# A change to a kernel

A Trainium2 kernel in raw Bass. Each change is traced through the code before it is run; then its result is given, and at the end why.

## The inputs

From the reference program:

~~~python
kernel_name = 'mk_prb_d1_jaxref_r8_664e59'
_drawn_inputs = setup_inputs
def setup_inputs(seed: int=0):
    np.random.seed(seed)
    _w = jnp.asarray
    def _L0_attn_setup():
        import jax, jax.numpy as jnp
        import numpy as np
        ALPHA = 0.99
        EMBED_DIM = 128
        SEQ_LEN = 256
        BATCH = 4
        key = jax.random.key(seed)
        k1, k2, k3 = jax.random.split(key, 3)
        x = jax.random.normal(k1, (BATCH, SEQ_LEN, EMBED_DIM), dtype=jnp.float32)
        scale = 1.0 / np.sqrt(EMBED_DIM)
        W_qkv = jax.random.uniform(k2, (3 * EMBED_DIM, EMBED_DIM), dtype=jnp.float32, minval=-scale, maxval=scale)
        b_qkv = jax.random.uniform(k3, (3 * EMBED_DIM,), dtype=jnp.float32, minval=-scale, maxval=scale)
        return {'x': x, 'W_qkv': W_qkv, 'b_qkv': b_qkv}
    _L0_attn_in = _L0_attn_setup()
    def _L0_ffn_setup():
        import jax, jax.numpy as jnp
        import numpy as np
        B, K, D = (128, 32, 128)
        E = 32
        H = int(D * 0.25)
        def _rsqrt_uniform(key, shape, d):
            bound = d ** (-0.5)
            return jax.random.uniform(key, shape, jnp.float32, -bound, bound)
        key = jax.random.key(seed)
        ks = jax.random.split(key, 7)
        return {'x': jax.random.normal(ks[0], (B, K, D), jnp.float32), 'router_w': _rsqrt_uniform(ks[1], (E, D), D), 'router_b': _rsqrt_uniform(ks[2], (E,), D), 'weights1': _rsqrt_uniform(ks[3], (E, D, H), H), 'bias1': _rsqrt_uniform(ks[4], (E, H), H), 'weights2': _rsqrt_uniform(ks[5], (E, H, D), D), 'bias2': _rsqrt_uniform(ks[6], (E, D), D)}
    _L0_ffn_in = _L0_ffn_setup()
    _d = {'L0_attn_x': _L0_attn_in['x'], 'L0_attn_W_qkv': _L0_attn_in['W_qkv'], 'L0_attn_b_qkv': _L0_attn_in['b_qkv'], 'L0_ffn_router_w': _L0_ffn_in['router_w'], 'L0_ffn_router_b': _L0_ffn_in['router_b'], 'L0_ffn_weights1': _L0_ffn_in['weights1'], 'L0_ffn_bias1': _L0_ffn_in['bias1'], 'L0_ffn_weights2': _L0_ffn_in['weights2'], 'L0_ffn_bias2': _L0_ffn_in['bias2']}
    _x0 = _d['L0_attn_x']
    _d['L0_attn_x'] = jax.random.normal(jax.random.fold_in(jax.random.key(seed), 1), (8, 256, 128), dtype=_x0.dtype)
    del _x0
    return _d
def setup_inputs(seed=0):
    import zlib
    import numpy as np
    out = dict(_drawn_inputs(seed))
    spreads = {}
    factors = {'L0_ffn_bias1': 8.0, 'L0_ffn_bias2': 3.534}
    for name, (base, spread) in spreads.items():
        noise = np.random.default_rng([zlib.crc32(name.encode()), seed]).standard_normal(out[name].shape)
        drawn = base * np.exp(spread * noise) if base else spread * noise
        out[name] = jnp.asarray(drawn.astype(out[name].dtype))
    for name, factor in factors.items():
        out[name] = (out[name] * factor).astype(out[name].dtype)
    return out
~~~

## The kernel

This version passes the check below.

~~~python
from contextlib import ExitStack
import numpy as np
import concourse.bass as bass
from concourse import mybir
F32 = mybir.dt.float32
F32R = mybir.dt.float32r
BF16 = mybir.dt.bfloat16
ALU = mybir.AluOpType
ACT = mybir.ActivationFunctionType
AX = mybir.AxisListType
P = 128
D = 128
SEQ = 256
BATCH = 8
TOK = BATCH * SEQ
GT = 512
NG = TOK // GT
NT = GT // P
NS = GT // SEQ
E = 32
H = 32
EB = P // H
NB = E // EB
VW = D + E + 1
ALPHA = 0.99
EPS = 1e-5
WARM = 9
QUAD = 4
RP = QUAD
RH = NB
Q = QUAD
BR = 2 * E
HT = NT // 2
W1_ENDS = (QUAD, QUAD + 2, NB)
W2_ENDS = (QUAD, NB)
OFF = float(2.0 ** 120)
LOWEST = float(np.finfo(np.float32).min)
A_ID = 0
A_Q = A_ID + P
A_BQ = A_Q + D
A_BK = A_BQ + 1
A_K = A_BK + 1
A_ROW = A_K + D
A_W = A_ROW + VW
L_ROW = 0
L_DESC = L_ROW + VW
L_GATE = L_DESC + E
L_B2 = L_GATE + E // QUAD
L_B1 = L_B2 + D
L_UNIT = L_B1 + H
L_W = L_UNIT + NB
S_G = 0
S_W = S_G + D
S_U = S_W + 1
S_C = S_U + 1 + D
def decay_mask():
    j, i = np.arange(P)[:, None], np.arange(SEQ)[None, :]
    decay = np.float32(ALPHA) ** np.maximum(i - j, 0).astype(np.float32)
    return np.where(i >= j, decay / np.float32(np.sqrt(D)), 0).astype(np.float32)
def expert_gates():
    row, col = np.arange(P)[:, None], np.arange(E // QUAD)[None, :]
    own = (col // EB * QUAD + row // E) * EB + col % EB
    return np.where(row % E == own, OFF, -OFF).astype(np.float32)
def wait(eng, sem, value):
    if value > 0:
        eng.wait_ge(sem, value)
def build(nc, x_d, xT_d, early_d, late_d, w1_d, w2_d, mask_d, out_d):
    with ExitStack() as ctx:
        def sb(name, shape, dt=F32):
            return ctx.enter_context(nc.sbuf_tensor(name, shape, dt))
        def ps(name, shape=(P, GT), dt=F32):
            return ctx.enter_context(nc.psum_tensor(name, list(shape), dt))
        def sem(name):
            return ctx.enter_context(nc.semaphore(name))
        early = sb("early", [P, A_W])
        late = sb("late", [P, L_W])
        mask = sb("mask", [P, SEQ])
        ident_bf = sb("ident_bf", [P, P], BF16)
        w1 = sb("w1", [P, E * H])
        w1_hi = sb("w1_hi", [P, E * H], F32R)
        w1_lo = sb("w1_lo", [P, E * H], F32R)
        w2 = sb("w2", [P, NB * D])
        w2_hi = sb("w2_hi", [P, NB * D], F32R)
        w2_lo = sb("w2_lo", [P, NB * D], F32R)
        row_w = early[:, A_ROW:A_W]
        row_b = late[:, L_ROW:L_DESC]
        g_hi = sb("g_hi", [P, D], F32R)
        g_lo = sb("g_lo", [P, D], F32R)
        u_col = sb("u_col", [P, 1])
        lean_b = sb("lean_b", [P, 1])
        bqk = sb("bqk", [P, 1])
        ones = sb("ones", [P, P])
        minus_half = sb("minus_half", [P, NT])
        warm = sb("warm", [P, 1])
        b2_parts = sb("b2_parts", [P, D], F32R)
        b1_hi = sb("b1_hi", [P, H], F32R)
        gate = sb("gate", [P, NB // QUAD, EB, H], F32R)
        unit_hi = sb("unit_hi", [P, NB], F32R)
        unit_rest = sb("unit_rest", [P, NB, 2], F32R)
        rest_out = sb("rest_out", [P, 1])
        rest_back = sb("rest_back", [P, 1])
        x = sb("x", [P, TOK])
        xT_hi = sb("xT_hi", [P, TOK], F32R)
        xT_lo = sb("xT_lo", [P, TOK], F32R)
        route = sb("route", [P, TOK], F32R)
        x_byT = sb("x_byT", [P, TOK])
        attT = sb("attT", [P, TOK])
        outT = sb("outT", [P, TOK])
        stats = sb("stats", [P, NT, 6])
        mv = sb("mv", [P, NT, 2])
        var_eps = sb("var_eps", [P, NT])
        rstd = sb("rstd", [P, NT])
        xn = sb("xn", [P, NT, D])
        xT = [sb(f"xT{i}", [P, NT, P]) for i in range(2)]
        v = [sb(f"v{i}", [P, NT, D]) for i in range(2)]
        v_hi = [sb(f"v_hi{i}", [P, NS, D], F32R) for i in range(2)]
        v_lo = [sb(f"v_lo{i}", [P, NS, D], F32R) for i in range(2)]
        logits = sb("logits", [P, NT, E])
        lean = sb("lean", [P, NT])
        keyT = sb("keyT", [P, NT, P])
        keyT_hi = sb("keyT_hi", [P, NS, P], F32R)
        keyT_lo = sb("keyT_lo", [P, NS, P], F32R)
        top = sb("top", [P, NT])
        is_top = sb("is_top", [P, NT, E])
        rank = sb("rank", [P, NT, E])
        top_rank = sb("top_rank", [P, NT])
        onehot = sb("onehot", [P, NT, Q, E], BF16)
        sc0 = sb("sc0", [P, NS, SEQ])
        sc0_hi = sb("sc0_hi", [P, NS, SEQ], F32R)
        sc0_lo = sb("sc0_lo", [P, NS, SEQ], F32R)
        sc1 = sb("sc1", [P, NS, P])
        hid_hi = sb("hid_hi", [P, RH, GT], F32R)
        hid_lo = sb("hid_lo", [P, RH, GT], F32R)
        ps_hid = [ps(f"ps_hid{i}") for i in range(RP)]
        ps_y = ps("ps_y")
        ps_t = ps("ps_t")
        ps_a = ps("ps_a")
        ps_b = ps("ps_b")
        x0_in, xrest_in, xT_in = [sem(name) for name in ("x0_in", "xrest_in", "xT_in")]
        early_in, late_in, mask_in = [sem(name) for name in ("early_in", "late_in", "mask_in")]
        w1_in, w2_in = [sem(name) for name in ("w1_in", "w2_in")]
        out_stored = sem("out_stored")
        ones_ready, half_set, bqk_ready, setup_mm, rowb_ready = [
            sem(name) for name in ("ones_ready", "half_set", "bqk_ready", "setup_mm", "rowb_ready")]
        warm_done = sem("warm_done")
        g_hi_ready, g_lo_ready, roww_ready, u_ready, ident_ready = [
            sem(name) for name in ("g_hi_ready", "g_lo_ready", "roww_ready", "u_ready", "ident_ready")]
        w1_hi_ready, w1_lo_ready, w2_hi_ready, w2_lo_ready = [
            sem(name) for name in ("w1_hi_ready", "w1_lo_ready", "w2_hi_ready", "w2_lo_ready")]
        b2_hi_ready, b2_ready, b1_ready, gate_ready, unit_ready, rest_mm, rest_ready = [
            sem(name) for name in ("b2_hi_ready", "b2_ready", "b1_ready", "gate_ready", "unit_ready",
                                   "rest_mm", "rest_ready")]
        stats_step, eps_ready, rstd_ready, xn_ready = [
            sem(name) for name in ("stats_step", "eps_ready", "rstd_ready", "xn_ready")]
        xT_mm, xT_ready, xT_late_ready, xT_hi_ready, xT_lo_ready = [
            sem(name) for name in ("xT_mm", "xT_ready", "xT_late_ready", "xT_hi_ready", "xT_lo_ready")]
        rows_mm, lean_ready, v_ready, v_hi_ready, v_lo_ready = [
            sem(name) for name in ("rows_mm", "lean_ready", "v_ready", "v_hi_ready", "v_lo_ready")]
        key_mm, key_ready, key_hi_ready, key_lo_ready = [
            sem(name) for name in ("key_mm", "key_ready", "key_hi_ready", "key_lo_ready")]
        argmax_step, onehot_ready, route_mm, route_ready = [
            sem(name) for name in ("argmax_step", "onehot_ready", "route_mm", "route_ready")]
        sc_mm, sc_ready, sc_hi_ready, sc_lo_ready = [
            sem(name) for name in ("sc_mm", "sc_ready", "sc_hi_ready", "sc_lo_ready")]
        att_mm, att_ready, out_ready, half_mm, half_ready = [
            sem(name) for name in ("att_mm", "att_ready", "out_ready", "half_mm", "half_ready")]
        hid_mm, hid_hi_ready, hid_lo_ready, hid_used = [
            sem(name) for name in ("hid_mm", "hid_hi_ready", "hid_lo_ready", "hid_used")]
        last = NG - 1
        def cols(t, n):
            return t[:, bass.ts(n, GT)]
        def half(t, h):
            return t[:, last * GT + h * GT // 2:last * GT + (h + 1) * GT // 2]
        def last_y(h):
            return (ps_y, ps_a)[h][:, 0:GT // 2]
        def first(h):
            return slice(h * GT // 2, (h + 1) * GT // 2)
        xk_first = [ps_t[:, 0:GT // 2], ps_y[:, 0:GT // 2]]
        set_up, set_up_late = ps_hid[QUAD - 1], ps_hid[QUAD - 2]
        def hid_bank(k):
            return ps_hid[k % RP][:]
        def route_bank(n):
            return ps_y if n == 0 else ps_t
        def piece_of(ends, piece):
            return slice((0, *ends)[piece] * P, ends[piece] * P)
        def pieces_for(ends, b):
            return 1 + sum(b >= end for end in ends)
        block = ctx.enter_context(nc.Block())
        @block.sync
        def _(sp):
            sp.dma_start(x[:, 0:GT], x_d[:, 0:GT]).then_inc(x0_in, 16)
            sp.wait_ge(x0_in, 16)
            sp.dma_start(w1[:], w1_d).then_inc(w1_in, 16)
            sp.dma_start(late[:], late_d).then_inc(late_in, 16)
            sp.dma_start(w2[:], w2_d).then_inc(w2_in, 16)
            sp.dma_start(mask[:], mask_d).then_inc(mask_in, 16)
            sp.dma_start(x[:, GT:], x_d[:, GT:]).then_inc(xrest_in, 16)
            sp.dma_start(x_byT[:], xT_d).then_inc(xT_in, 16)
            for n in range(last):
                sp.wait_ge(out_ready, n + 1)
                sp.dma_start(cols(out_d, n), cols(outT, n)).then_inc(out_stored, 16)
            for h in range(2):
                sp.wait_ge(half_ready, h + 1)
                sp.dma_start(half(out_d, h), half(outT, h)).then_inc(out_stored, 16)
            sp.wait_ge(out_stored, 16 * (NG + 1))
        @block.gpsimd
        def _(pool):
            pool.memset(ones[:], 1.0).then_inc(ones_ready, 1)
            pool.memset(minus_half[:], -0.5).then_inc(half_set, 1)
            def norm_scale(n):
                wait(pool, eps_ready, n + 2)
                pool.tensor_tensor(rstd[:], var_eps[:], minus_half[:], ALU.pow).then_inc(rstd_ready, 1)
            def norm_scale_first(h):
                tiles = slice(h * HT, (h + 1) * HT)
                wait(pool, eps_ready, h + 1)
                pool.tensor_tensor(rstd[:, tiles], var_eps[:, tiles], minus_half[:, tiles],
                                   ALU.pow).then_inc(rstd_ready, 1)
            def split_values(n):
                wait(pool, v_hi_ready, n + 1)
                wait(pool, att_mm, n - 1)
                pool.tensor_tensor(v_lo[n % 2][:], v[n % 2][:, 0:NT:2, :], v_hi[n % 2][:].bitcast(F32),
                                   ALU.subtract).then_inc(v_lo_ready, 1)
            def split_keys(n):
                wait(pool, key_hi_ready, n + 1)
                wait(pool, sc_mm, n)
                pool.tensor_tensor(keyT_lo[:], keyT[:, 0:NT:2, :], keyT_hi[:].bitcast(F32),
                                   ALU.subtract).then_inc(key_lo_ready, 1)
            def split_scores(n):
                wait(pool, sc_hi_ready, n + 1)
                wait(pool, att_mm, n)
                pool.tensor_tensor(sc0_lo[:], sc0[:], sc0_hi[:].bitcast(F32),
                                   ALU.subtract).then_inc(sc_lo_ready, 1)
            def split_w1(piece):
                w = piece_of(W1_ENDS, piece)
                wait(pool, w1_hi_ready, min(piece, 1) + 1)
                pool.tensor_tensor(w1_lo[:, w], w1[:, w], w1_hi[:, w].bitcast(F32),
                                   ALU.subtract).then_inc(w1_lo_ready, 1)
            def split_w2(piece):
                w = piece_of(W2_ENDS, piece)
                wait(pool, w2_hi_ready, piece + 1)
                pool.tensor_tensor(w2_lo[:, w], w2[:, w], w2_hi[:, w].bitcast(F32),
                                   ALU.subtract).then_inc(w2_lo_ready, 1)
            pool.wait_ge(half_set, 1)
            norm_scale_first(0)
            norm_scale_first(1)
            split_w1(0)
            pool.wait_ge(gate_ready, 1)
            split_keys(0)
            split_w1(1)
            split_w1(2)
            norm_scale(1)
            pool.wait_ge(xn_ready, 2 * NT)
            split_w2(0)
            split_values(0)
            split_scores(0)
            split_w2(1)
            norm_scale(2)
            split_values(1)
            split_keys(1)
            for g in range(1, NG):
                split_scores(g)
                if g + 2 < NG:
                    norm_scale(g + 2)
                if g < last:
                    split_values(g + 1)
                    split_keys(g + 1)
        @block.scalar
        def _(act):
            def hidden_hi(g, b):
                k = g * NB + b
                wait(act, hid_mm, k + 1)
                wait(act, hid_used, k + 1 - RH)
                act.activation(hid_hi[:, b, :], hid_bank(k), ACT.Relu).then_inc(hid_hi_ready, 1)
            def evacuate_x(n):
                wait(act, xT_mm, n + 2)
                act.activation(xT[n % 2][:], ps_t[:], ACT.Copy).then_inc(xT_ready, 1)
                act.activation(cols(xT_hi, n), ps_t[:], ACT.Copy).then_inc(xT_hi_ready, 1)
            def value_hi(n):
                wait(act, v_ready, 2 * n + 2)
                wait(act, att_mm, n - 1)
                act.activation(v_hi[n % 2][:], v[n % 2][:, 0:NT:2, :], ACT.Copy).then_inc(v_hi_ready, 1)
            def evacuate_keys(n):
                wait(act, key_mm, n + 1)
                wait(act, sc_mm, n)
                wait(act, key_lo_ready, n)
                act.activation(keyT[:], ps_t[:], ACT.Identity, bias=u_col[:]).then_inc(key_ready, 1)
                act.activation(keyT_hi[:], ps_t[:].rearrange("p (t k) -> p t k", t=NT)[:, 0:NT:2, :],
                               ACT.Identity, bias=u_col[:]).then_inc(key_hi_ready, 1)
            def evacuate_route(n):
                wait(act, route_mm, n + 1)
                act.activation(cols(route, n), route_bank(n)[:], ACT.Copy).then_inc(route_ready, 1)
            def scores_hi(n):
                wait(act, sc_ready, n + 1)
                wait(act, att_mm, n)
                act.activation(sc0_hi[:], sc0[:], ACT.Copy).then_inc(sc_hi_ready, 1)
            act.wait_ge(ones_ready, 1)
            act.activation(warm[:], ones[:, 0:1], ACT.Relu).then_inc(warm_done, 1)
            act.wait_ge(warm_done, 1)
            act.dma_start(early[:], early_d).then_inc(early_in, 16)
            act.wait_ge(setup_mm, 1)
            act.activation(row_w[:, D + E:VW], set_up[:, S_W:S_U], ACT.Copy).then_inc(roww_ready, 1)
            act.activation(u_col[:], set_up[:, S_U:S_U + 1], ACT.Copy).then_inc(u_ready, 1)
            act.activation(g_hi[:], set_up[:, 0:D], ACT.Copy).then_inc(g_hi_ready, 1)
            act.wait_ge(xT_mm, 1)
            act.activation(xT[0][:, 0:HT, :], xk_first[0], ACT.Copy).then_inc(xT_ready, 1)
            act.activation(xT_hi[:, first(0)], xk_first[0], ACT.Copy).then_inc(xT_hi_ready, 1)
            act.wait_ge(w1_in, 16)
            w1_early, w1_rest = slice(0, W1_ENDS[0] * P), slice(W1_ENDS[0] * P, E * H)
            act.activation(w1_hi[:, w1_early], w1[:, w1_early], ACT.Copy).then_inc(w1_hi_ready, 1)
            act.wait_ge(xT_late_ready, 1)
            act.activation(xT_hi[:, first(1)], xk_first[1], ACT.Copy).then_inc(xT_hi_ready, 1)
            act.wait_ge(setup_mm, 2)
            act.activation(lean_b[:], set_up_late[:, 0:1], ACT.Copy).then_inc(rowb_ready, 1)
            act.wait_ge(late_in, 16)
            act.activation(b1_hi[:], late[:, L_B1:L_UNIT], ACT.Copy).then_inc(b1_ready, 1)
            act.activation(unit_hi[:], late[:, L_UNIT:L_W], ACT.Copy).then_inc(b1_ready, 1)
            act.activation(b2_parts[:], late[:, L_B2:L_B1], ACT.Copy).then_inc(b2_hi_ready, 1)
            act.activation(w1_hi[:, w1_rest], w1[:, w1_rest], ACT.Copy).then_inc(w1_hi_ready, 1)
            act.wait_ge(u_ready, 1)
            evacuate_keys(0)
            evacuate_route(0)
            act.wait_ge(w2_in, 16)
            w2_early, w2_late = slice(0, W2_ENDS[0] * D), slice(W2_ENDS[0] * D, NB * D)
            act.activation(w2_hi[:, w2_early], w2[:, w2_early], ACT.Copy).then_inc(w2_hi_ready, 1)
            for g in range(NG):
                n = g + 1
                for b in range(QUAD):
                    hidden_hi(g, b)
                if g == 0:
                    act.activation(w2_hi[:, w2_late], w2[:, w2_late], ACT.Copy).then_inc(w2_hi_ready, 1)
                    value_hi(0)
                    act.wait_ge(rest_mm, 1)
                    act.activation(rest_out[:], ps_t[:, 0:1], ACT.Copy).then_inc(rest_ready, 1)
                    act.activation(rest_back[:], ps_t[:, 0:1], ACT.Copy, scale=-1.0).then_inc(rest_ready, 1)
                    scores_hi(0)
                if g < last:
                    evacuate_x(n)
                if g > 0:
                    scores_hi(g)
                for b in range(QUAD, NB):
                    hidden_hi(g, b)
                if g < last:
                    evacuate_route(n)
                    value_hi(n)
                    evacuate_keys(n)
        @block.vector
        def _(dve):
            def hidden_lo(g, b):
                k = g * NB + b
                wait(dve, hid_hi_ready, k + 1)
                dve.scalar_tensor_tensor(hid_lo[:, b, :], hid_bank(k), unit_rest[:, b, 0:1].bitcast(F32),
                                         hid_hi[:, b, :].bitcast(F32), ALU.max, ALU.subtract).then_inc(hid_lo_ready, 1)
            def norm_sums(n):
                for t in range(NT):
                    part = dve.bn_stats(stats[:, t, :], x[:, n * GT + t * P:n * GT + (t + 1) * P])
                part.then_inc(stats_step, 1)
            def norm_moments(n):
                wait(dve, stats_step, 2 * n + 3)
                for t in range(NT):
                    part = dve.bn_aggr(mv[:, t, :], stats[:, t, :])
                part.then_inc(stats_step, 1)
                wait(dve, stats_step, 2 * n + 4)
                wait(dve, rstd_ready, n + 1)
                dve.tensor_scalar(var_eps[:], mv[:, :, 1], EPS, None, ALU.add).then_inc(eps_ready, 1)
            def norm_stats_first(h):
                tiles = range(h * HT, (h + 1) * HT)
                for t in tiles:
                    part = dve.bn_stats(stats[:, t, :], x[:, t * P:(t + 1) * P])
                part.then_inc(stats_step, 1)
                wait(dve, stats_step, 2 * h + 1)
                for t in tiles:
                    part = dve.bn_aggr(mv[:, t, :], stats[:, t, :])
                part.then_inc(stats_step, 1)
                wait(dve, stats_step, 2 * h + 2)
                dve.tensor_scalar(var_eps[:, tiles.start:tiles.stop], mv[:, tiles.start:tiles.stop, 1], EPS, None,
                                  ALU.add).then_inc(eps_ready, 1)
            def norm_apply(n, tiles=range(NT)):
                wait(dve, rstd_ready, n + 2 if tiles.start == 0 and n > 0 else tiles.stop // HT)
                wait(dve, xT_mm, n + 1 if n > 0 else 0)
                for t in tiles:
                    dve.tensor_scalar(xn[:, t, :], x[:, n * GT + t * P:n * GT + (t + 1) * P],
                                      mv[:, t, 0:1], rstd[:, t:t + 1], ALU.subtract,
                                      ALU.mult).then_inc(xn_ready, 1)
            def split_x(n):
                wait(dve, xT_hi_ready, n + 2)
                dve.tensor_tensor(cols(xT_lo, n), ps_t[:], cols(xT_hi, n).bitcast(F32),
                                  ALU.subtract).then_inc(xT_lo_ready, 1)
            def evacuate_leanings(n):
                wait(dve, rows_mm, 2 * n + 2)
                for k, bank in enumerate((ps_a, ps_b)):
                    dve.tensor_tensor(lean[:, 2 * k:2 * k + 2],
                                      bank[:].rearrange("p (t c) -> p t c", t=2)[:, :, D + E],
                                      lean_b[:].broadcast_to([P, 2]), ALU.add).then_inc(lean_ready, 1)
            def build_gate():
                shape = [P, E // QUAD, H]
                dve.tensor_tensor(gate[:].rearrange("p q e h -> p (q e) h"),
                                  b1_hi[:].bitcast(F32).unsqueeze(1).broadcast_to(shape),
                                  late[:, L_GATE:L_B2].unsqueeze(2).broadcast_to(shape),
                                  ALU.min).then_inc(gate_ready, 1)
            def evacuate_values(n):
                wait(dve, rows_mm, 2 * n + 2)
                wait(dve, att_mm, n - 1)
                wait(dve, v_lo_ready, n - 1)
                for k, bank in enumerate((ps_a, ps_b)):
                    dve.tensor_tensor(v[n % 2][:, 2 * k:2 * k + 2, :],
                                      bank[:].rearrange("p (t c) -> p t c", t=2)[:, :, 0:D],
                                      row_b[:, 0:D].unsqueeze(1).broadcast_to([P, 2, D]),
                                      ALU.add).then_inc(v_ready, 1)
            def top_logits(n, k):
                wait(dve, rows_mm, 2 * n + k + 1)
                for t in (2 * k, 2 * k + 1):
                    bank = (ps_a, ps_b)[k]
                    c = (t % 2) * SEQ + D
                    part = dve.tensor_tensor_reduce(logits[:, t, :], bank[:, c:c + E], row_b[:, D:D + E], 1.0,
                                                    LOWEST, ALU.add, ALU.max, top[:, t:t + 1])
                if k == 1:
                    part.then_inc(argmax_step, 1)
            def rank_top(n):
                wait(dve, argmax_step, 4 * n + 1)
                dve.tensor_tensor(is_top[:], logits[:], top[:].unsqueeze(2).broadcast_to([P, NT, E]),
                                  ALU.is_equal).then_inc(argmax_step, 1)
                wait(dve, argmax_step, 4 * n + 2)
                dve.tensor_tensor(rank[:], is_top[:],
                                  late[:, L_DESC:L_GATE].unsqueeze(1).broadcast_to([P, NT, E]),
                                  ALU.mult).then_inc(argmax_step, 1)
                wait(dve, argmax_step, 4 * n + 3)
                dve.tensor_reduce(top_rank[:], rank[:], AX.X, ALU.max).then_inc(argmax_step, 1)
                wait(dve, argmax_step, 4 * n + 4)
                wait(dve, route_mm, n)
                dve.tensor_tensor(onehot[:], rank[:].unsqueeze(2).broadcast_to([P, NT, Q, E]),
                                  top_rank[:].unsqueeze(2).unsqueeze(3).broadcast_to([P, NT, Q, E]),
                                  ALU.is_equal).then_inc(onehot_ready, 1)
            def mask_scores(n):
                wait(dve, sc_mm, n + 1)
                wait(dve, lean_ready, 2 * n + 2)
                wait(dve, att_mm, n)
                wait(dve, sc_lo_ready, n)
                for s in range(NS):
                    dve.scalar_tensor_tensor(sc0[:, s, :], ps_a[:, s * SEQ:(s + 1) * SEQ],
                                             lean[:, 2 * s:2 * s + 1], mask[:],
                                             ALU.add, ALU.mult)
                for s in range(NS):
                    part = dve.scalar_tensor_tensor(sc1[:, s, :], ps_b[:, s * P:(s + 1) * P],
                                                    lean[:, 2 * s + 1:2 * s + 2], mask[:, 0:P],
                                                    ALU.add, ALU.mult)
                part.then_inc(sc_ready, 1)
            def add_attention(n):
                wait(dve, att_mm, n + 1)
                wait(dve, rest_ready, 2)
                dve.scalar_tensor_tensor(cols(attT, n), ps_t[:], rest_back[:], cols(x_byT, n), ALU.add,
                                         ALU.add).then_inc(att_ready, 1)
            def combine(g):
                wait(dve, att_ready, g + 1)
                wait(dve, hid_used, NB * (g + 1))
                dve.scalar_tensor_tensor(cols(outT, g), ps_y[:], rest_out[:], cols(attT, g), ALU.max,
                                         ALU.add).then_inc(out_ready, 1)
            def combine_half(h):
                if h == 0:
                    wait(dve, att_ready, NG)
                wait(dve, half_mm, h + 1)
                dve.scalar_tensor_tensor(half(outT, h), last_y(h), rest_out[:], half(attT, h), ALU.max,
                                         ALU.add).then_inc(half_ready, 1)
            def split_x_first(h):
                wait(dve, xT_hi_ready, h + 1)
                dve.tensor_tensor(xT_lo[:, first(h)], xk_first[h], xT_hi[:, first(h)].bitcast(F32),
                                  ALU.subtract).then_inc(xT_lo_ready, 1)
            dve.wait_ge(x0_in, 16)
            norm_stats_first(0)
            norm_stats_first(1)
            norm_apply(0, range(0, HT))
            dve.wait_ge(early_in, 16)
            dve.tensor_tensor(bqk[:], early[:, A_BQ:A_BK], early[:, A_BK:A_K], ALU.mult).then_inc(bqk_ready, 1)
            norm_apply(0, range(HT, NT))
            dve.tensor_copy(ident_bf[:], early[:, A_ID:A_Q]).then_inc(ident_ready, 1)
            dve.wait_ge(g_hi_ready, 1)
            dve.tensor_tensor(g_lo[:], set_up[:, 0:D], g_hi[:].bitcast(F32), ALU.subtract).then_inc(g_lo_ready, 1)
            dve.wait_ge(xT_mm, 2)
            dve.tensor_copy(xT[0][:, HT:, :], xk_first[1]).then_inc(xT_late_ready, 1)
            split_x_first(0)
            dve.wait_ge(late_in, 16)
            top_logits(0, 0)
            split_x_first(1)
            top_logits(0, 1)
            rank_top(0)
            dve.wait_ge(b1_ready, 2)
            build_gate()
            dve.tensor_tensor(unit_rest[:], unit_hi[:].bitcast(F32).unsqueeze(2).broadcast_to([P, NB, 2]),
                              late[:, L_UNIT:L_W].unsqueeze(2).broadcast_to([P, NB, 2]),
                              ALU.subtract).then_inc(unit_ready, 1)
            dve.wait_ge(b2_hi_ready, 1)
            low = slice(E, BR)
            dve.tensor_tensor(b2_parts[low, :], late[low, L_B2:L_B1], b2_parts[low, :].bitcast(F32),
                              ALU.subtract).then_inc(b2_ready, 1)
            dve.wait_ge(rowb_ready, 1)
            evacuate_leanings(0)
            evacuate_values(0)
            dve.wait_ge(xrest_in, 16)
            norm_sums(1)
            dve.wait_ge(unit_ready, 1)
            hidden_lo(0, 0)
            hidden_lo(0, 1)
            norm_moments(1)
            hidden_lo(0, 2)
            hidden_lo(0, 3)
            norm_apply(1)
            dve.wait_ge(mask_in, 16)
            dve.wait_ge(xT_in, 16)
            for g in range(NG):
                n = g + 1
                if g > 0:
                    for b in range(QUAD):
                        hidden_lo(g, b)
                mask_scores(g)
                if g > 0:
                    combine(g - 1)
                if n < last:
                    norm_sums(n + 1)
                if g < last:
                    split_x(n)
                hidden_lo(g, QUAD)
                if g < last:
                    top_logits(n, 0)
                    top_logits(n, 1)
                hidden_lo(g, QUAD + 1)
                if g < last:
                    rank_top(n)
                add_attention(g)
                for b in range(QUAD + 2, NB):
                    hidden_lo(g, b)
                if n < last:
                    norm_moments(n + 1)
                if g < last:
                    evacuate_leanings(n)
                    evacuate_values(n)
                if n < last:
                    norm_apply(n + 1)
            combine_half(0)
            combine_half(1)
        @block.tensor
        def _(pe):
            ident = early[:, A_ID:A_Q]
            pieces = [slice(h * GT // 2, (h + 1) * GT // 2) for h in range(2)]
            def hidden(g, b):
                k = g * NB + b
                w = slice(b * P, (b + 1) * P)
                acc = hid_bank(k)
                wait(pe, hid_lo_ready, k + 1 - RP)
                if g > 0 and b == 0:
                    wait(pe, xT_lo_ready, g + 2)
                if g == 0 and b in W1_ENDS:
                    wait(pe, w1_lo_ready, pieces_for(W1_ENDS, b))
                pe.matmul(acc, w1_hi[:, w], cols(xT_hi, g), start=True, stop=False)
                pe.matmul(acc, w1_hi[:, w], cols(xT_lo, g), start=False, stop=False)
                pe.matmul(acc, w1_lo[:, w], cols(xT_hi, g), start=False, stop=False)
            def lead_hidden():
                lead = [(ps_hid[b][:], slice(b * P, (b + 1) * P)) for b in range(QUAD)]
                wait(pe, rowb_ready, 1)
                wait(pe, g_lo_ready, 1)
                for acc, w in lead:
                    pe.matmul(acc, w1_hi[:, w], cols(xT_hi, 0), start=True, stop=False)
                key_products(0)
                for acc, w in lead:
                    pe.matmul(acc, w1_hi[:, w], cols(xT_lo, 0), start=False, stop=False)
                pe.wait_ge(ident_ready, 1)
                spread_route(0)
                wait(pe, w1_lo_ready, 1)
                for acc, w in lead:
                    pe.matmul(acc, w1_lo[:, w], cols(xT_hi, 0), start=False, stop=False)
            def quad_gates(g, q):
                if g == 0 and q == 0:
                    wait(pe, gate_ready, 1)
                    wait(pe, route_ready, 1)
                for i in range(QUAD):
                    rows = slice(i * E, (i + 1) * E)
                    pe.matmul(hid_bank(g * NB + q * QUAD + i), gate[rows, q].rearrange("p e h -> p (e h)"),
                              cols(route, g)[rows], start=False, stop=True).then_inc(hid_mm, 1)
            def rest_product():
                wait(pe, unit_ready, 1)
                wait(pe, w2_hi_ready, 2)
                for b in range(NB):
                    part = pe.matmul(ps_t[:, 0:2], w2_hi[:, b * D:(b + 1) * D], unit_rest[:, b, :],
                                     start=b == 0, stop=b == NB - 1)
                part.then_inc(rest_mm, 1)
            def output(g, b):
                k = g * NB + b
                w = slice(b * D, (b + 1) * D)
                if b == 0:
                    wait(pe, out_ready, g)
                    if g == 0:
                        wait(pe, b2_ready, 1)
                    pe.matmul(ps_y[:], b2_parts[:], cols(route, g), start=True, stop=False)
                wait(pe, hid_lo_ready, k + 1)
                if g == 0 and (b == 0 or b in W2_ENDS):
                    wait(pe, w2_lo_ready, pieces_for(W2_ENDS, b))
                pe.matmul(ps_y[:], w2_hi[:, w], hid_hi[:, b, :], start=False, stop=False)
                pe.matmul(ps_y[:], w2_lo[:, w], hid_hi[:, b, :], start=False, stop=False)
                pe.matmul(ps_y[:], w2_hi[:, w], hid_lo[:, b, :], start=False,
                          stop=b == NB - 1).then_inc(hid_used, 1)
            def last_output(b):
                k = last * NB + b
                w = slice(b * D, (b + 1) * D)
                if b == 0:
                    wait(pe, out_ready, last)
                    for h in range(2):
                        pe.matmul(last_y(h), b2_parts[:], half(route, h), start=True, stop=False)
                wait(pe, hid_lo_ready, k + 1)
                if b < NB - 1:
                    for h, piece in enumerate(pieces):
                        pe.matmul(last_y(h), w2_hi[:, w], hid_hi[:, b, piece], start=False, stop=False)
                    for h, piece in enumerate(pieces):
                        pe.matmul(last_y(h), w2_lo[:, w], hid_hi[:, b, piece], start=False, stop=False)
                for h, piece in enumerate(pieces):
                    if b == NB - 1:
                        pe.matmul(last_y(h), w2_hi[:, w], hid_hi[:, b, piece], start=False, stop=False)
                        pe.matmul(last_y(h), w2_lo[:, w], hid_hi[:, b, piece], start=False, stop=False)
                    product = pe.matmul(last_y(h), w2_hi[:, w], hid_lo[:, b, piece], start=False,
                                        stop=b == NB - 1)
                    if b == NB - 1:
                        product.then_inc(half_mm, 1)
            def transpose_x(n):
                if n == 1:
                    wait(pe, rest_ready, 2)
                wait(pe, xn_ready, NT * (n + 1))
                for t in range(NT):
                    part = pe.transpose(ps_t[:, t * P:(t + 1) * P], xn[:, t, :], ident)
                part.then_inc(xT_mm, 1)
            def transpose_first(h):
                for t in range(HT):
                    wait(pe, xn_ready, h * HT + t + 1)
                    part = pe.transpose(xk_first[h][:, t * P:(t + 1) * P], xn[:, h * HT + t, :], ident)
                part.then_inc(xT_mm, 1)
            def row_products(n):
                if n == 1:
                    wait(pe, sc_ready, 1)
                wait(pe, xT_ready, n + 1)
                for t in range(NT):
                    if n == 0 and t == HT:
                        wait(pe, xT_late_ready, 1)
                    bank = (ps_a, ps_b)[t // 2]
                    part = pe.matmul(bank[:, (t % 2) * SEQ:(t % 2) * SEQ + VW], xT[n % 2][:, t, :], row_w,
                                     start=True, stop=True)
                    if t % 2 == 1:
                        part.then_inc(rows_mm, 1)
            def spread_route(n):
                if n == 0:
                    wait(pe, onehot_ready, 1)
                wait(pe, att_ready, n)
                for t in range(NT):
                    part = pe.matmul(route_bank(n)[:, t * P:(t + 1) * P],
                                     onehot[:, t].rearrange("p q e -> p (q e)"), ident_bf[:],
                                     start=True, stop=True)
                part.then_inc(route_mm, 1)
            def key_products(n):
                if n == 0:
                    wait(pe, xT_lo_ready, 2)
                else:
                    wait(pe, route_ready, n + 1)
                pe.matmul(ps_t[:], g_hi[:], cols(xT_hi, n), start=True, stop=False)
                pe.matmul(ps_t[:], g_hi[:], cols(xT_lo, n), start=False, stop=False)
                pe.matmul(ps_t[:], g_lo[:], cols(xT_hi, n), start=False, stop=True).then_inc(key_mm, 1)
            def score_products(n):
                wait(pe, key_lo_ready, n + 1)
                wait(pe, v_ready, 2 * n + 2)
                for s in range(NS):
                    xs_hi = xT_hi[:, n * GT + s * SEQ:n * GT + (s + 1) * SEQ]
                    xs_lo = xT_lo[:, n * GT + s * SEQ:n * GT + (s + 1) * SEQ]
                    acc = ps_a[:, s * SEQ:(s + 1) * SEQ]
                    pe.matmul(acc, keyT_hi[:, s, :], xs_hi, start=True, stop=False)
                    pe.matmul(acc, keyT_hi[:, s, :], xs_lo, start=False, stop=False)
                    pe.matmul(acc, keyT_lo[:, s, :], xs_hi, start=False, stop=True)
                for s in range(NS):
                    part = pe.matmul(ps_b[:, s * P:(s + 1) * P], keyT[:, 2 * s + 1, :], xT[n % 2][:, 2 * s + 1, :],
                                     start=True, stop=True)
                part.then_inc(sc_mm, 1)
            def attention_products(n):
                if n < last:
                    wait(pe, xT_lo_ready, n + 3)
                wait(pe, sc_lo_ready, n + 1)
                for s in range(NS):
                    acc = ps_t[:, s * SEQ:(s + 1) * SEQ]
                    pe.matmul(acc, v_hi[n % 2][:, s, :], sc0_hi[:, s, :], start=True, stop=False)
                    pe.matmul(acc, v_hi[n % 2][:, s, :], sc0_lo[:, s, :], start=False, stop=False)
                    pe.matmul(acc, v_lo[n % 2][:, s, :], sc0_hi[:, s, :], start=False, stop=False)
                    part = pe.matmul(ps_t[:, s * SEQ + P:(s + 1) * SEQ], v[n % 2][:, 2 * s + 1, :], sc1[:, s, :],
                                     start=False, stop=True)
                part.then_inc(att_mm, 1)
            def keep_warm(count):
                for _ in range(count):
                    pe.matmul(ps_hid[0][:, 0:P], ones[:], ones[:], start=True, stop=True)
            pe.wait_ge(ones_ready, 1)
            keep_warm(WARM)
            pe.wait_ge(early_in, 16)
            wq, wk = early[:, A_Q:A_BQ], early[:, A_K:A_ROW]
            pe.matmul(set_up[:, S_G:S_U], wk, early[:, A_Q:A_BK], start=True, stop=True)
            pe.matmul(set_up[:, S_U:S_C], wq, early[:, A_BK:A_ROW], start=True, stop=True).then_inc(setup_mm, 1)
            transpose_first(0)
            pe.wait_ge(bqk_ready, 1)
            pe.matmul(set_up_late[:, 0:1], ones[:], bqk[:], start=True, stop=True).then_inc(setup_mm, 1)
            keep_warm(1)
            transpose_first(1)
            pe.wait_ge(roww_ready, 1)
            row_products(0)
            lead_hidden()
            quad_gates(0, 0)
            for g in range(NG):
                n = g + 1
                if g > 0:
                    output(g - 1, 4)
                    output(g - 1, 5)
                score_products(g)
                if g > 0:
                    if g < last:
                        transpose_x(n)
                    output(g - 1, 6)
                    output(g - 1, 7)
                hidden(g, 4)
                hidden(g, 5)
                if g == 0:
                    rest_product()
                hidden(g, 6)
                hidden(g, 7)
                if g == 0:
                    transpose_x(1)
                quad_gates(g, 1)
                write_y = output if g < last else (lambda _, b: last_output(b))
                if g > 0:
                    attention_products(g)
                    if g < last:
                        row_products(n)
                write_y(g, 0)
                if g == 0:
                    row_products(1)
                write_y(g, 1)
                write_y(g, 2)
                if g == 0:
                    attention_products(0)
                write_y(g, 3)
                if g < last:
                    hidden(n, 0)
                    hidden(n, 1)
                    spread_route(n)
                    hidden(n, 2)
                    hidden(n, 3)
                    key_products(n)
                    quad_gates(n, 0)
            for b in range(QUAD, NB):
                last_output(b)
def kernel(L0_attn_x, L0_attn_W_qkv, L0_attn_b_qkv, L0_ffn_router_w, L0_ffn_router_b,
           L0_ffn_weights1, L0_ffn_bias1, L0_ffn_weights2, L0_ffn_bias2):
    import concourse.bacc as bacc
    from concourse.bass_utils import run_bass_kernel_spmd
    xs, w, b = np.asarray(L0_attn_x), np.asarray(L0_attn_W_qkv), np.asarray(L0_attn_b_qkv)
    wq, wk, wv = w[0:D], w[D:2 * D], w[2 * D:]
    rows_w = np.concatenate([wv.T, np.asarray(L0_ffn_router_w).T, np.zeros((D, 1), np.float32)], axis=1)
    rows_b = np.concatenate([b[2 * D:], np.asarray(L0_ffn_router_b), np.zeros(1, np.float32)])
    b2 = np.zeros((P, D), np.float32)
    b2[0:BR] = np.concatenate([np.asarray(L0_ffn_bias2)] * 2)
    b1 = np.asarray(L0_ffn_bias1)
    ranks = np.broadcast_to((E - np.arange(E)).astype(np.float32), (P, E))
    data = {
        "in_x": xs.reshape(TOK // P, P, D).transpose(1, 0, 2).reshape(P, TOK),
        "in_xT": xs.reshape(TOK, D).T,
        "in_early": np.concatenate([np.eye(P, dtype=np.float32), wq, b[0:D, None], b[D:2 * D, None], wk, rows_w],
                                   axis=1),
        "in_late": np.concatenate([np.broadcast_to(rows_b, (P, VW)), ranks, expert_gates(), b2,
                                   np.concatenate([b1] * Q), b1.reshape(NB, P).T], axis=1),
        "in_w1": np.asarray(L0_ffn_weights1).transpose(1, 0, 2).reshape(D, E * H),
        "in_w2": np.asarray(L0_ffn_weights2).reshape(NB, P, D).transpose(1, 0, 2).reshape(P, NB * D),
        "in_mask": decay_mask(),
    }
    data = {k: np.ascontiguousarray(v) for k, v in data.items()}
    nc = bacc.Bacc("TRN2", target_bir_lowering=False, num_devices=1)
    aps = [nc.dram_tensor(k, v.shape, mybir.dt.from_np(v.dtype), kind="ExternalInput").ap()
           for k, v in data.items()]
    out = nc.dram_tensor("outT_d", (P, TOK), F32, kind="ExternalOutput").ap()
    build(nc, *aps, out)
    got = run_bass_kernel_spmd(nc, [data], core_ids=[0]).results[0]["outT_d"]
    return got.T.reshape(BATCH, SEQ, D)
~~~

## The check

Each version is built for the chip and then run in the instruction-level simulator with its race detector on. The run must end, and the outputs must be finite and agree with the reference within bounds. A version can fail by a data race, a semaphore race, a deadlock, NaN or inf, wrong values, a read of memory that it has not written, or a refusal by the build. The simulator fills memory that was never written with NaN and refuses most reads of bytes that still belong to an earlier tile.

## Change 1, to the kernel above

~~~diff
--- before.py
+++ after.py
@@ -136,13 +136,12 @@
         ps_t = ps("ps_t")
         ps_a = ps("ps_a")
         ps_b = ps("ps_b")
-        x0_in, xrest_in, xT_in = [sem(name) for name in ("x0_in", "xrest_in", "xT_in")]
+        x0_in, x1_in, xrest_in, xT_in = [sem(name) for name in ("x0_in", "x1_in", "xrest_in", "xT_in")]
         early_in, late_in, mask_in = [sem(name) for name in ("early_in", "late_in", "mask_in")]
         w1_in, w2_in = [sem(name) for name in ("w1_in", "w2_in")]
         out_stored = sem("out_stored")
         ones_ready, half_set, bqk_ready, setup_mm, rowb_ready = [
             sem(name) for name in ("ones_ready", "half_set", "bqk_ready", "setup_mm", "rowb_ready")]
-        warm_done = sem("warm_done")
         g_hi_ready, g_lo_ready, roww_ready, u_ready, ident_ready = [
             sem(name) for name in ("g_hi_ready", "g_lo_ready", "roww_ready", "u_ready", "ident_ready")]
         w1_hi_ready, w1_lo_ready, w2_hi_ready, w2_lo_ready = [
@@ -185,13 +184,17 @@
             return slice((0, *ends)[piece] * P, ends[piece] * P)
         def pieces_for(ends, b):
             return 1 + sum(b >= end for end in ends)
+        w1_early, w1_rest = slice(0, W1_ENDS[0] * P), slice(W1_ENDS[0] * P, E * H)
         block = ctx.enter_context(nc.Block())
         @block.sync
         def _(sp):
-            sp.dma_start(x[:, 0:GT], x_d[:, 0:GT]).then_inc(x0_in, 16)
+            sp.dma_start(x[:, first(0)], x_d[:, first(0)]).then_inc(x0_in, 16)
+            sp.dma_start(early[:], early_d).then_inc(early_in, 16)
             sp.wait_ge(x0_in, 16)
-            sp.dma_start(w1[:], w1_d).then_inc(w1_in, 16)
+            sp.wait_ge(x1_in, 16)
+            sp.dma_start(w1[:, w1_early], w1_d[:, w1_early]).then_inc(w1_in, 16)
             sp.dma_start(late[:], late_d).then_inc(late_in, 16)
+            sp.dma_start(w1[:, w1_rest], w1_d[:, w1_rest]).then_inc(w1_in, 16)
             sp.dma_start(w2[:], w2_d).then_inc(w2_in, 16)
             sp.dma_start(mask[:], mask_d).then_inc(mask_in, 16)
             sp.dma_start(x[:, GT:], x_d[:, GT:]).then_inc(xrest_in, 16)
@@ -293,10 +296,9 @@
                 wait(act, sc_ready, n + 1)
                 wait(act, att_mm, n)
                 act.activation(sc0_hi[:], sc0[:], ACT.Copy).then_inc(sc_hi_ready, 1)
+            act.dma_start(x[:, first(1)], x_d[:, first(1)]).then_inc(x1_in, 16)
             act.wait_ge(ones_ready, 1)
-            act.activation(warm[:], ones[:, 0:1], ACT.Relu).then_inc(warm_done, 1)
-            act.wait_ge(warm_done, 1)
-            act.dma_start(early[:], early_d).then_inc(early_in, 16)
+            act.activation(warm[:], ones[:, 0:1], ACT.Relu)
             act.wait_ge(setup_mm, 1)
             act.activation(row_w[:, D + E:VW], set_up[:, S_W:S_U], ACT.Copy).then_inc(roww_ready, 1)
             act.activation(u_col[:], set_up[:, S_U:S_U + 1], ACT.Copy).then_inc(u_ready, 1)
@@ -305,7 +307,6 @@
             act.activation(xT[0][:, 0:HT, :], xk_first[0], ACT.Copy).then_inc(xT_ready, 1)
             act.activation(xT_hi[:, first(0)], xk_first[0], ACT.Copy).then_inc(xT_hi_ready, 1)
             act.wait_ge(w1_in, 16)
-            w1_early, w1_rest = slice(0, W1_ENDS[0] * P), slice(W1_ENDS[0] * P, E * H)
             act.activation(w1_hi[:, w1_early], w1[:, w1_early], ACT.Copy).then_inc(w1_hi_ready, 1)
             act.wait_ge(xT_late_ready, 1)
             act.activation(xT_hi[:, first(1)], xk_first[1], ACT.Copy).then_inc(xT_hi_ready, 1)
@@ -315,6 +316,7 @@
             act.activation(b1_hi[:], late[:, L_B1:L_UNIT], ACT.Copy).then_inc(b1_ready, 1)
             act.activation(unit_hi[:], late[:, L_UNIT:L_W], ACT.Copy).then_inc(b1_ready, 1)
             act.activation(b2_parts[:], late[:, L_B2:L_B1], ACT.Copy).then_inc(b2_hi_ready, 1)
+            act.wait_ge(w1_in, 32)
             act.activation(w1_hi[:, w1_rest], w1[:, w1_rest], ACT.Copy).then_inc(w1_hi_ready, 1)
             act.wait_ge(u_ready, 1)
             evacuate_keys(0)
@@ -466,6 +468,7 @@
                                   ALU.subtract).then_inc(xT_lo_ready, 1)
             dve.wait_ge(x0_in, 16)
             norm_stats_first(0)
+            dve.wait_ge(x1_in, 16)
             norm_stats_first(1)
             norm_apply(0, range(0, HT))
             dve.wait_ge(early_in, 16)
~~~

### Trace

1. The hunks in diff order:
 - Semaphores: `x1_in` is added and `warm_done` is removed.
 - `w1_early` and `w1_rest` move from the scalar block up to `build`'s scope.
 - Sync block: the first `x` load shrinks to `first(0)`. The `early` load moves here on `early_in`. A wait on `x1_in` is added. The `w1` load becomes two DMAs, both on `w1_in`, with `late` between them.
 - Scalar block: an `x[:, first(1)]` DMA on `x1_in` becomes its first instruction. The `warm` activation loses its increment, and its wait and the `early` DMA go.
 - Scalar block: the local slice definitions go, and `act.wait_ge(w1_in, 32)` is added before the `w1_rest` copy.
 - Vector block: `dve.wait_ge(x1_in, 16)` is added between the two `norm_stats_first` calls.

2. Names and ranges. `first(h)` is `slice(h * GT // 2, (h + 1) * GT // 2)`, which gives 0:256 and 256:512. It is defined before `nc.Block()`, so both engine bodies see it. `w1_early` is 0:512, since `W1_ENDS[0]` is 4 and `P` is 128. `w1_rest` is 512:1024, since `E * H` is 1024. The two pieces cover `w1` with no gap and no overlap. The three `x` loads cover 0:256, 256:512 and 512:2048. One semaphore is added and one removed, so the count is unchanged.

3. Does any read of `x` outrun its half? `norm_stats_first(0)` reads tiles 0 and 1, columns 0 to 255, after `dve.wait_ge(x0_in, 16)`. `norm_stats_first(1)` reads tiles 2 and 3, columns 256 to 511, after `dve.wait_ge(x1_in, 16)`. `norm_apply(0, ...)` follows both on the vector queue. `x0_in` and `x1_in` each have exactly one DMA, so 16 means the whole piece has landed. The suspicion closes.

4. `early`. One DMA on `early_in` remains, now issued from sync. PE reads it after `pe.wait_ge(early_in, 16)`, and the vector engine reads it after `dve.wait_ge(early_in, 16)`. Scalar writes `row_w[:, D + E:VW]` inside `early` after `act.wait_ge(setup_mm, 1)`. That increment comes from PE matmuls that had waited for `early_in`, so the DMA's write precedes the scalar write. `ident_bf` is copied from other columns after its own wait. Nothing here is left unordered.

5. `warm`. The removed wait belonged only to the removed `act.dma_start(early[:], early_d)`. The activation writes `warm` and reads `ones[:, 0:1]` after `ones_ready`. No printed line reads `warm` or rewrites `ones`. The missing increment leaves nothing exposed.

6. Can the sync queue block for ever? `sp.wait_ge(x1_in, 16)` needs the scalar DMA, which is scalar's first instruction and has no wait before it. Sync then issues every remaining load without another wait. `act.wait_ge(w1_in, 32)` needs 16 + 16, and apart from that first scalar DMA both `w1` DMAs are issued independently of scalar. There is no cycle. Issuing a plain copy from scalar is legal, since that is one of the two hardware-generated DMA issuers.

7. `w1_in`, increments. Sync issues
 `sp.dma_start(w1[:, w1_early], w1_d[:, w1_early]).then_inc(w1_in, 16)`,
 then the `late` load, then
 `sp.dma_start(w1[:, w1_rest], w1_d[:, w1_rest]).then_inc(w1_in, 16)`.
 No wait stands between the first and third. The only waits before them are on `x0_in` and `x1_in`, which say nothing about `w1`. Both `w1` DMAs can therefore be in flight together.

8. `w1_in`, the first wait. Scalar executes `act.wait_ge(w1_in, 16)` and then copies `w1[:, w1_early]` into `w1_hi`. Does 16 imply that the early piece has landed? Each DMA spans 128 partitions, so each is spread over 16 engines and each engine posts +1 when its own share lands. The Trainium skill's DMA page states that completion is not FIFO per issuing engine, and that when two in-flight DMAs share one semaphore, the wait for the first can be met by the second's early engine completions. For example, 15 engines may finish the early piece and one of them may also finish its rest piece. The count is then 16 with one engine's early partitions still missing.

9. Is there an ordering elsewhere that saves that wait? Before it, scalar waits for `ones_ready`, `setup_mm` and `xT_mm`. None of those depends on either `w1` DMA. The third DMA's issue does not depend on scalar having passed the wait for 16 either. Nothing separates the two groups of increments, so the wait for 16 can be met by increments of either DMA. This is a semaphore race, and the copy of `w1[:, w1_early]` behind it is unordered with the early DMA's write.

10. The second wait. `act.wait_ge(w1_in, 32)` needs all increments of both DMAs, so `w1_hi[:, w1_rest]` is safe. On pool, `split_w1(0)` waits for `w1_hi_ready` at 1 and pieces 1 and 2 wait for 2. Pool's later pieces are covered by the wait for 32, but its piece 0 inherits the weak 16.

11. Do other shared counters have this form? `out_stored` is incremented by five DMAs, three from the loop and two halves. Its only wait is `16 * (NG + 1)`, which is 80, the full total. A wait for the total cannot be met by a subset, so that closes. `late_in`, `w2_in`, `mask_in`, `xrest_in` and `xT_in` each have one DMA.

12. Weighing. The `x` split, the moved `early` load, the unsynchronised `warm` write and the sync wait all close. The split `w1` load does not, because an intermediate threshold of 16 is taken on a semaphore that two concurrent DMAs raise. Its structure is the same on every schedule, although a simulation in which the early piece finishes first would still give right numbers. A race detector that treats DMAs of one queue as unordered should report it at the `w1_in` wait, ahead of the dependent data race on `w1`. The remaining chance of a pass rests on the detector treating same-queue completions as ordered. The forecast is a semaphore race.

Verdict before the run: it fails with a semaphore race (chance of passing: 13 in 100).

### Result

The version failed with a semaphore race.

~~~text
SemaphoreRace: Activation (I-146) waits for semaphore $107 w1_in >= 16, which can be met by SP (I-56) (incremented it to 16) and also by SP (I-58) (incremented it to 32): on hardware the wait may pass after either.
~~~

## Trying a fix

Steps 7 to 9 found it: the wait `w1_in >= 16` (I-146) can be met by I-56, the early load, or by I-58, the rest load. The repair gives I-58 its own semaphore, so the loads may stay in flight together.

~~~diff
--- before.py
+++ after.py
@@ -139,5 +139,5 @@
         x0_in, x1_in, xrest_in, xT_in = [sem(name) for name in ("x0_in", "x1_in", "xrest_in", "xT_in")]
         early_in, late_in, mask_in = [sem(name) for name in ("early_in", "late_in", "mask_in")]
-        w1_in, w2_in = [sem(name) for name in ("w1_in", "w2_in")]
+        w1_in, w1_rest_in, w2_in = [sem(name) for name in ("w1_in", "w1_rest_in", "w2_in")]
         out_stored = sem("out_stored")
         ones_ready, half_set, bqk_ready, setup_mm, rowb_ready = [
@@ -195,5 +195,5 @@
             sp.dma_start(w1[:, w1_early], w1_d[:, w1_early]).then_inc(w1_in, 16)
             sp.dma_start(late[:], late_d).then_inc(late_in, 16)
-            sp.dma_start(w1[:, w1_rest], w1_d[:, w1_rest]).then_inc(w1_in, 16)
+            sp.dma_start(w1[:, w1_rest], w1_d[:, w1_rest]).then_inc(w1_rest_in, 16)
             sp.dma_start(w2[:], w2_d).then_inc(w2_in, 16)
             sp.dma_start(mask[:], mask_d).then_inc(mask_in, 16)
@@ -317,5 +317,5 @@
             act.activation(unit_hi[:], late[:, L_UNIT:L_W], ACT.Copy).then_inc(b1_ready, 1)
             act.activation(b2_parts[:], late[:, L_B2:L_B1], ACT.Copy).then_inc(b2_hi_ready, 1)
-            act.wait_ge(w1_in, 32)
+            act.wait_ge(w1_rest_in, 16)
             act.activation(w1_hi[:, w1_rest], w1[:, w1_rest], ACT.Copy).then_inc(w1_hi_ready, 1)
             act.wait_ge(u_ready, 1)
~~~

Each of `w1_in` and `w1_rest_in` now has one DMA of 16 and one wait for 16, so each wait covers its whole piece. Both copies and the pool splits behind them are ordered. The new cost is one more semaphore, and the names do not clash with the slice `w1_rest`. The split `x` loads and the moved `early` load keep single-DMA semaphores. A second fault hidden by the first is the remaining risk, and it looks small. Chance of passing: 95 in 100.

The patched version passed the check.

The pass confirms that the shared count was the fault reported and that no second fault stood behind it in this check; the patched version was not run on a chip. The patch cures the fault: each wait for 16 now has a single DMA behind it. The two `w1` loads may still be in flight together, so no overlap and no part of the change is given up.

## Why change 1 failed

The rule is in the message ("may pass after either") and in the Trainium skill's DMA page: two DMAs in flight on one semaphore can fill each other's count, so a value below the total names neither. Before the change a single DMA loaded all of `w1`, and 16 was its total.

The fault is one that a chip could meet: that page reports stale partitions in one test program on trn2 from this pattern. Here `w1_hi` could be copied from bytes not yet landed (not run on a chip).

The trace in hindsight. The forecast was right. Steps 7 to 9 decided it and hold: no wait between the two `w1` DMAs, an intermediate wait for 16, and nothing scalar waits on earlier that depends on either. Step 12 left open whether the checker orders completions of one queue; the message settles that it does not for I-56 and I-58. The patched version keeps the `x` split, the moved `early` load and the `warm` write without an increment, so the check accepts those closings as well.

To carry over. When one load is split into several DMAs, check every wait below the total on a shared semaphore. Such a wait is safe when the increments that it does not count are ordered after the wait itself, or after the increments that it counts, for instance because the later DMA is issued only once the earlier one has completed. Otherwise give the pieces separate semaphores, or wait for the full total before the first piece is read.
